# A change to a kernel

A Trainium2 kernel in raw Bass. Each change is traced through the code before it is run; then its result is given, and at the end why.

## The inputs

The reference program's inputs, by name, type and shape:

~~~text
x: float32 [50000, 128]
src: int32 [12500]
dst: int32 [12500]
edge_type_16: int32 [12500]
edge_weight: float32 [12500]
L0_gnn_pool_w: float32 [128, 128]
L0_gnn_pool_b: float32 [128]
L0_gnn_ln_pool_g: float32 [128]
L0_gnn_ln_pool_b: float32 [128]
L0_gnn_final_w: float32 [256, 128]
L0_gnn_final_b: float32 [128]
L0_gnn_ln_final_g: float32 [128]
L0_gnn_ln_final_b: float32 [128]
L0_gnn_coeff_raw: float32 []
L1_gnn_weight: float32 [9, 128, 128]
L1_gnn_comp: float32 [16, 8]
L1_gnn_bias: float32 [128]
~~~

## The kernel

This version passes the check below. Parts that the changes do not touch are left out, as marked.

~~~python
from contextlib import ExitStack
import concourse.bass as bass
from concourse import mybir
P = 128
CH = 4
SRC = CH
NB = 8
REL = 16
PARTS = 3
LN_EPS = 1e-5
# ... lines 11 to 16 stand in the diff
F32 = mybir.dt.float32
BF16 = mybir.dt.bfloat16
I32 = mybir.dt.int32
U32 = mybir.dt.uint32
U8 = mybir.dt.uint8
AX_X = mybir.AxisListType.X
def need(eng, sem, count):
    if isinstance(count, int) and count <= 0:
        return
    eng.wait_ge(sem, count)
class Chain:
# ... lines 28 to 33 left out
    def need(self, at):
        self.eng.wait_ge(self.sem, self.base + at)
    def link(self, ins):
        self.need(self.mark(ins))
# ... lines 38 to 55 left out
def gnn_kernel(nc, x, src_cols, dst_cols, dst_next_cols, dst_rows, dst_prev_rows, type_line,
               weight_cols, pool_w, pool_b, ln_pool_g, ln_pool_b, final_w, final_b, ln_final_g, ln_final_b,
               coeff_raw, weight, comp, bias, out):
    N, D = x.shape
    TILES = src_cols.shape[1]
    EP = TILES * P
    ROWS = CH * P
    DENSE = -(-N // ROWS)
    TAIL = (N - (DENSE - 1) * ROWS) // CH
    EDGE = -(-TILES // CH)
    GROUPS = DENSE + EDGE
    LAST_TILES = TILES - (EDGE - 1) * CH
    PAIRS = TILES // PAIR
    assert DENSE == TILES and D == P and (N - (DENSE - 1) * ROWS) % CH == 0 and TILES % PAIR == 0
    LAST_A = GROUPS + 6
    LOOP_A = 2 * SLOTS
    LOOP_A_END = LOOP_A + (DENSE - 2 - LOOP_A) // UNROLL * UNROLL
    LOOP_E = -(-(DENSE + 7) // SLOTS) * SLOTS
    LOOP_E_END = LOOP_E + (GROUPS - 1 - LOOP_E) // SLOTS * SLOTS
    PLAN_A = [(0, LOOP_A - 1, 0), (LOOP_A, LOOP_A_END - 1, UNROLL), (LOOP_A_END, LOOP_E - 1, 0),
              (LOOP_E, LOOP_E_END - 1, SLOTS), (LOOP_E_END, LAST_A, 0)]
# ... lines 77 to 81 left out
    mask_line = nc.dram_tensor("mask_line", [1, TILES * P], U8).ap()
    x_dst_table = nc.dram_tensor("x_dst_table", [P, TILES * D], F32).ap()
    with ExitStack() as ctx:
        def sb(name, shape, dt=F32):
            return ctx.enter_context(nc.sbuf_tensor(name, shape, dt))
        def sem(name):
            return ctx.enter_context(nc.semaphore(name))
        ident = sb("ident", [P, P])
        part_id = sb("part_id", [P, 1])
        row_mean = sb("row_mean", [P, 16])
# ... lines 92 to 98 stand in the diff
        comp_rest = sb("comp_rest", [PARTS * REL, 2, NB])
        comp_rep = sb("comp_rep", [PARTS * REL, NB, P], BF16)
# ... lines 101 to 106 stand in the diff
        dst_n = sb("dst_n", [P, TILES], I32)
        scat_i = sb("scat_i", [P, TILES], I32)
        same_next = sb("same_next", [P, TILES])
        e_scale = sb("e_scale", [P, TILES])
        e_weight = sb("e_weight", [P, TILES])
        inv_deg = sb("inv_deg", [P, TILES])
        same_prev = sb("same_prev", [P, EP], U8)
        onehot = sb("onehot", [PARTS * REL, EP], BF16)
        d_cur = sb("d_cur", [TILES, P], I32)
        d_prev = sb("d_prev", [TILES, P], I32)
        carry = sb("carry", [1, 3, P])
        carry_col = sb("carry_col", [TILES, 1])
        same_rows = sb("same_rows", [TILES, P], U8)
# ... lines 120 to 131 left out
        agg_all = sb("agg_all", [P, EDGE * CH, D])
        y_root = sb("y_root", [P, EDGE * CH * D])
        w_raw = y_root[:, 0:12 * D].rearrange("p (w d) -> p w d", w=12)
        zero = hp
        x1 = work[:, 0:2 * CH, :].rearrange("p (b c) d -> p b c d", b=2)
# ... lines 137 to 143 stand in the diff
            return y_root[0:PARTS, (20 + k) * D:(20 + k) * D + n * D // 2].bitcast(BF16).rearrange("p (v d) -> p v d", v=n)
        seg = agg_now[0:TILES, :, :, :].rearrange("p b c d -> p (b c) d")
        prod = work[:, :, :].rearrange("p (b m t) d -> p b m t d", b=2, m=NB)
        sums = agg_now[:, 0, :, :].rearrange("p (b t) d -> p b t d", b=2)
        y_rows = agg_now[:, 1, :, :].rearrange("p (b t) d -> p b t d", b=2)
        ps = ctx.enter_context(nc.psum_tensor("ps", [P, 8, 512], F32))
        def banks(a, n):
            return ps[:, a:a + n, :].rearrange("p b n -> p (b n)")
        XT, H = banks(0, 2), [banks(2, 1), banks(3, 1)]
        HD, HG = H
        VT, HE, PT = banks(4, 1), ps[:, 5, 0:D], ps[:, 5, D:2 * D]
        Y = [banks(6, 1), banks(7, 1)]
# ... lines 156 to 165 stand in the diff
            return [sem(f"{name}{j}") for j in range(n)]
        rows_in, dst_in, src_in = sems("rows_in", SLOTS), sems("dst_in", SLOTS), sems("src_in", SLOTS)
        dst_stored = sems("dst_stored", SLOTS)
        x1_stored, x1_scattered, out_stored = sems("x1_stored", 2), sems("x1_scattered", 2), sems("out_stored", 2)
        x1_in, out_scattered = sems("x1_in", SLOTS), sems("out_scattered", SLOTS)
        full = (DENSE - 1) * ROWS
        x_groups, x1_groups, out_groups = (
            t[0:full, :].rearrange("(g p c) d -> g p (c d)", p=P, c=CH) for t in (x, x1_table, out))
# ... lines 174 to 181 stand in the diff
        def is_group(c, k):
            return 0 <= c - k < GROUPS
        def is_dense(c, k):
            return 0 <= c - k < DENSE
        def pool_shares(c, k):
            return is_dense(c, k)
        def is_tile(c, k):
            return 0 <= c - k < TILES
# ... lines 190 to 194 left out
        def _(sp):
            def load(i, c):
                g, slot = SLOTS * i + c, c % SLOTS
                flat = rows[:, slot, 0:CH, :].rearrange("p c d -> p (c d)")
                if c == DENSE - 1:
                    into, of = flat[0:TAIL], x_tail
                elif c < DENSE:
                    into, of = flat, x_groups[g]
                elif c == GROUPS - 1:
                    into, of = flat[:, 0:LAST_TILES * D], x_dst_table[:, (g - DENSE) * CH * D:TILES * D]
                else:
                    into, of = flat, x_dst_table[:, bass.ds((g - DENSE) * CH * D, CH * D)]
                sp.dma_start(into, of).then_inc(rows_in[slot], 16)
            sp.dma_start(w_raw[:, W_TOP, :], final_w[0:D, :]).then_inc(S["first_in"], 16)
            load(0, 0)
            for tile, ap in ((d_cur, dst_rows), (d_prev, dst_prev_rows)):
                sp.dma_start(tile[:, :], ap).then_inc(S["rows_of_dst_in"], 16)
            sp.dma_start(w_raw[:, W_POOL, :], pool_w).then_inc(S["pool_in"], 16)
            def step(i, c):
                s = SLOTS * i + c
                b = c % 2
                if is_group(c, -1) and c + 1 < DENSE - 1 and c != 1:
                    need(sp, S["dve_v"], s - 2)
                    load(i, c + 1)
                if c == 0:
                    sp.wait_ge(S["mask_made"], 1)
                    sp.dma_start(mask_line.rearrange("o (t e) -> (o t) e", e=P), same_rows[:, :]).then_inc(S["mask_stored"], 16)
                    load(0, 2)
                    sp.wait_ge(S["mask_stored"], 16)
                    sp.dma_start(same_prev[:, :], mask_line.broadcast_to([P, EP])).then_inc(S["masks_in"], 16)
                if c == 1:
                    for w, ap in ((W_BOT, final_w[D:2 * D, :]), (W_ROOT, weight[NB])):
                        sp.dma_start(w_raw[:, w, :], ap).then_inc(S["rest_in"], 16)
                    sp.dma_start(w_raw[:, W_BASE:W_BASE + NB, :], weight[0:NB].rearrange("b k n -> k b n")) \
                        .then_inc(S["bases_in"], 16)
                if is_tile(c, 0):
                    slot = c % SLOTS
                    sp.wait_ge(dst_in[slot], 16 * since(i, c + SLOTS, slot, SLOTS))
                    sp.dma_start(x_dst_table[:, bass.ds(s * D, D)], x_dst[:, slot, :]).then_inc(dst_stored[slot], 16)
                if c + 1 in (DENSE, DENSE + 2):
                    for j in range(SLOTS):
                        sp.wait_ge(dst_stored[j], 16 * (len(range(j, TILES, SLOTS)) - (c + 1 == DENSE)))
# ... lines 237 to 250 stand in the diff
                    b_ = x1[:, b, :, :].rearrange("p c d -> p (c d)")
                    tail = c - 4 == DENSE - 1
                    sp.dma_start(x1_tail if tail else x1_groups[s - 4], b_[0:TAIL] if tail else b_) \
                        .then_inc(x1_stored[b], 16)
                if is_dense(c, 7):
                    sp.wait_ge(S["act_o"], s - 6)
                    b_ = outb[:, b, :, :].rearrange("p c d -> p (c d)")
                    tail = c - 7 == DENSE - 1
                    sp.dma_start(out_tail if tail else out_groups[s - 7], b_[0:TAIL] if tail else b_) \
                        .then_inc(out_stored[b], 16)
            run_steps(sp, PLAN_A, step)
        @block.gpsimd
        def _(pool):
            for tile, ap in ((src_i, src_cols), (dst_i, dst_cols)):
                pool.dma_start(tile[:, :], ap).then_inc(S["index_in"], 16)
# ... lines 266 to 271 stand in the diff
            pool.memset(carry[:, :, :], 0.0).then_inc(S["const_ready"], 1)
            pool.wait_ge(S["const_ready"], N_CONST)
            pool.affine_select(out=ident[:, :], in_=zero[:, :], compare_op=ALU.not_equal, fill=1.0, base=0,
                               pattern=[[-1, P]], channel_multiplier=1).then_inc(S["ident_ready"], 1)
            pool.wait_ge(S["index_in"], 16 * 2)
# ... lines 277 to 279 left out
            def by(columns, t):
                return bass.IndirectOffsetOnAxis(ap=columns[:, t:t + 1].bitcast(U32), axis=0)
# ... lines 282 to 290 left out
            def step(s):
                b = s % 2
                if pool_shares(s, 4):
# ... lines 294 to 297 left out
                    pool.tensor_scalar(x1[:, b, CH - 1, :], hn[:, (s - 4) % SLOTS, CH - 1, :],
                                       st[:, 7, ROOT - 1:ROOT], st[:, 3, CH - 1:CH], ALU.mult, ALU.add) \
# ... lines 300 to 302 left out
                if is_tile(s, 1):
                    pool.wait_ge(S["dve_te"], s)
                    q = pooled[:, b, :]
                    pool.tensor_tensor(q, q, vec_raw[:, BET_P, :], ALU.add).then_inc(S["pool_p"], 1)
                if is_dense(s, 1):
                    pool.wait_ge(S["dve_t"], s)
                    h = hn[:, (s - 1) % SLOTS, :, :]
                    pool.tensor_tensor(h, h, vec_raw[:, BET_F:BET_F + 1, :].broadcast_to([P, CH, D]),
                                       ALU.add).then_inc(S["pool_b"], 1)
                if is_tile(s, -2):
# ... lines 313 to 318 left out
                if is_group(s, 4) and not is_dense(s, 4):
                    d = s - 4 - DENSE
                    n = LAST_TILES if s - 4 == GROUPS - 1 else CH
                    if d == 0:
                        pool.wait_ge(S["scat_ready"], 1)
                        for j in range(2):
                            pool.wait_ge(x1_stored[j], 16 * (DENSE // 2))
# ... lines 326 to 332 left out
            for b, n in ((0, n_even), (1, EDGE - n_even)):
                short = (GROUPS + 3) % 2 == b
                pool.wait_ge(x1_scattered[b], 16 * (n * CH - (CH - LAST_TILES) * short))
            for j in range(2):
                pool.wait_ge(out_stored[j], 16 * (DENSE // 2))
# ... lines 338 to 344 left out
            def step_c(s):
                if s + 2 < PAIRS:
                    need(pool, S["pe_g"], s - 1)
# ... lines 348 to 359 left out
        def _(pe):
            pe.wait_ge(S["ident_ready"], 1)
            pe.wait_ge(S["const_ready"], N_CONST)
            def step(i, c):
                s = SLOTS * i + c
                slot, b = c % SLOTS, c % 2
                def dense_products(bank, bias_row, w, edge):
                    pe.matmul(bank, ones3[:, :], bias3[:, bias_row, :], start=True, stop=False,
                              skip_group_check=True)
                    for m in range(CH):
                        last = pe.matmul(bank[:, cols(m, m + 1)], xT[:, 1 - b, m, :], w_cen[:, w, :],
                                         start=False, stop=not edge, skip_group_check=True)
                        if edge:
                            last = pe.matmul(bank[:, cols(m, m + 1)], agg_now[:, 1 - b, m, :],
                                             w_cen[:, W_BOT, :], start=False, stop=True, skip_group_check=True)
# ... lines 375 to 382 stand in the diff
                    dense_products(HD, 0, W_TOP, 0).then_inc(S["pe_b"], 1)
                elif is_group(c, 1):
                    pe.wait_ge(S["act_a"], s)
                    pe.wait_ge(S["dve_h"], DENSE)
                    pe.wait_ge(S["dve_t"], s - 2)
                    dense_products(H[1 - b], 0, W_TOP, True).then_inc(S["pe_b"], 1)
                if is_tile(c, 2):
# ... lines 390 to 392 left out
                if c == 1:
                    pe.wait_ge(S["setup_dve"], 2)
                if is_tile(c, 1):
                    pe.matmul(HE, xT[:, 1 - b, SRC, :], w_cen[:, W_POOL, :],
# ... lines 397 to 403 stand in the diff
                    if is_tile(c, 0):
                        pe.wait_ge(src_in[slot], 16 * since(i, c + SLOTS, slot, SLOTS))
                    for m in range(CH + 1 if is_tile(c, 0) else CH):
# ... lines 407 to 413 stand in the diff
                        pe.wait_ge(S["pool_x"], s - 4)
                    need(pe, S["act_c"], s - 5)
                    for m in range(CH):
                        last = pe.transpose(VT[:, cols(m, m + 1)], x1[:, 1 - b, m, :], ident[:, :])
                    last.then_inc(S["pe_c"], 1)
# ... lines 419 to 431 stand in the diff
                pe.matmul(GT[0:1, P:P + TILES], seg[:, 2, P - 1:P], ident[0:TILES, 0:TILES], start=True, stop=True) \
                    .then_inc(S["deg_pe"], 1)
            def carries():
                pe.wait_ge(S["deg_dve"], 2)
                pe.matmul(GT[0:TILES, 0:1], carry[0:1, 2, 0:TILES], one[0:1, 0:1], start=True, stop=True) \
                    .then_inc(S["deg_pe"], 1)
# ... lines 438 to 449 stand in the diff
                if 0 <= c - 2 < PAIRS:
                    pe.wait_ge(S["dve_prod"], PAIR * (s - 1))
                    need(pe, S["dve_sum"], s - 4)
                    for m in range(NB):
                        last = pe.matmul(MT[b][:, 0:PAIR * D], w_cen[:, W_BASE + m, :],
                                         prod[:, b, m, :, :].rearrange("p t d -> p (t d)"),
                                         start=(m == 0), stop=(m == NB - 1))
                    last.then_inc(S["pe_m"], 1)
                if c < PAIRS:
                    need(pe, S["act_g"], s)
                    pe.wait_ge(x1_in[slot], 16 * PAIR * since(i, c + SLOTS, slot, SLOTS))
                    for n in range(PAIR):
                        last = pe.transpose(GT[:, cols(n, n + 1)], rows[:, slot, n, :], ident[:, :])
                    last.then_inc(S["pe_g"], 1)
                def coefficients(n):
                    if c < PAIRS:
                        need(pe, S["dve_prod"], PAIR * (s - 1) + n + 1)
                        for m in range(NB):
                            last = pe.matmul(CB[n][:, cols(m, m + 1)], comp_rep[:, m, :],
                                             onehot[:, bass.ds((s * PAIR + n) * P, P)], start=True, stop=True,
                                             skip_group_check=True)
# ... lines 471 to 481 left out
        def _(act):
            vectors = (final_b, bias, pool_b, ln_final_g, ln_final_b, ln_pool_g, ln_pool_b)
            def vector_in(v, landed):
                act.dma_start(vec_raw[:, v, :], vectors[v].broadcast_to([P, D])).then_inc(landed, 16)
            act.dma_start(soft[:, 0:1], coeff_raw.broadcast_to([P, 1])).then_inc(S["coeff_in"], 16)
# ... lines 487 to 495 left out
            nc.scalar.activation(soft[:, 3:4], soft[:, 2:3], ACT.Ln, bias=1.0).then_inc(S["soft_act"], 1)
            nc.scalar.activation(soft[:, 6:7], soft[:, 2:3], ACT.Sqrt)
            def later_loads():
                vector_in(1, S["rest_in"])
                act.dma_start(dst_n[:, :], dst_next_cols).then_inc(S["edges_in"], 16)
                for k in range(PARTS):
                    act.dma_start(comp_raw[k * REL:(k + 1) * REL, :], comp).then_inc(S["edges_in"], 16)
            def step(i, c):
                s = SLOTS * i + c
                b = c % 2
                if is_group(c, 0):
                    act.wait_ge(S["pe_a"], s + 1)
                    need(act, S["pe_b"], s - 1)
                    if is_dense(c, 2):
                        act.wait_ge(S["pe_bg"], s - 1)
                    n = CH + 1 if is_tile(c, 0) else CH
                    if not is_dense(c, 0):
                        act.wait_ge(S["dve_scan"], TILES - 2 if c < DENSE + 2 else TILES)
                        nc.scalar.copy(agg_now[:, b, :, :], agg_all[:, bass.ds((s - DENSE) * CH, CH), :])
                    nc.scalar.copy(xT[:, b, 0:n, :].rearrange("p c d -> p (c d)"), XT[:, cols(0, n)]) \
                        .then_inc(S["act_a"], 1)
                if c == 0:
                    later_loads()
                if 1 <= c <= GROUPS + 3:
# ... lines 520 to 522 left out
                    if pool_shares(c, 5):
                        act.wait_ge(S["pool_x"], s - 4)
                    if is_group(c, 8):
                        act.wait_ge(S["act_o"], s - 7)
                    nc.scalar.activation(st[:, 7, :], st[:, 6, :], ACT.Sqrt).then_inc(S["act_q"], 1)
# ... lines 528 to 534 stand in the diff
                    if is_dense(c, 6):
                        act.wait_ge(x1_stored[b], 16 * since(i, c, 4 + b, 2))
                    elif is_group(c, 6):
                        act.wait_ge(x1_scattered[b], 16 * CH * since(i, c, DENSE + 4 + (b + DENSE + 4) % 2, 2))
                    for m in range(CH - pool_shares(c, 4)):
                        last = nc.scalar.activation(x1[:, b, m, :], hn[:, (c - 4) % SLOTS, m, :], ACT.Identity,
                                                    bias=st[:, 3, m:m + 1], scale=st[:, 7, RES + m:RES + m + 1])
                    last.then_inc(S["act_x"], 1)
                if is_dense(c, 6):
                    act.wait_ge(S["pe_d"], s - 5)
                    need(act, S["dve_q"], s - 1)
                    for m in range(CH):
                        last = nc.scalar.activation(junk[:, b, m, :], Y[b][:, cols(m, m + 1)], ACT.Square,
                                                    accum_out=ysq[:, b, m:m + 1])
                    last.then_inc(S["act_y"], 1)
                if is_dense(c, 7):
# ... lines 551 to 553 left out
                    for m in range(CH):
                        last = nc.scalar.activation(outb[:, b, m, :], Y[1 - b][:, cols(m, m + 1)], ACT.Copy,
                                                    scale=st[:, 7, ROOT + m:ROOT + m + 1])
                    last.then_inc(S["act_o"], 1)
                elif is_group(c, 7):
                    act.wait_ge(S["pe_d"], s - 6)
                    nc.scalar.copy(y_root[:, bass.ds((s - 7 - DENSE) * CH * D, CH * D)], Y[1 - b]) \
                        .then_inc(S["act_o"], 1)
            run_steps(act, PLAN_A, step)
            def step_c(i, c):
                s = SLOTS * i + c
                b = c % 2
                if c < PAIRS:
                    act.wait_ge(S["pe_g"], s + 1)
                    need(act, S["dve_prod"], PAIR * (s - 1))
                    nc.scalar.copy(xT[:, b, 0:PAIR, :].rearrange("p c d -> p (c d)"), GT[:, 0:PAIR * D]) \
                        .then_inc(S["act_g"], 1)
# ... lines 571 to 583 left out
        def _(dve):
# ... lines 585 to 588 left out
            def centre(to, of, mean):
                n = to.shape[1]
                own.link(dve.tensor_reduce(mean, of, AX_X, ALU.add))
                own.link(dve.tensor_scalar(mean, mean, 1.0 / D, None, ALU.mult))
                own.mark(dve.tensor_tensor(to, of, mean.unsqueeze(2).broadcast_to([P, n, D]), ALU.subtract))
            dve.wait_ge(S["const_ready"], N_CONST)
            for k in (1, 2):
                own.mark(dve.tensor_scalar(part_mask[:, 0, k:k + 1], part_id[:, :], float(k), -1.0, ALU.is_ge, ALU.mult))
            def comp_masks():
                own.mark(dve.tensor_scalar(part_mask[:, 1, 0:1], part_id[:, :], float(REL), None, ALU.is_lt))
                own.mark(dve.tensor_scalar(part_mask[:, 1, 2:3], part_id[:, :], float(2 * REL), None, ALU.is_ge))
                own.link(dve.tensor_scalar(part_mask[:, 1, 1:2], part_id[:, :], float(REL), None, ALU.is_ge))
                own.link(dve.tensor_tensor(part_mask[:, 1, 1:2], part_mask[:, 1, 1:2], part_mask[:, 1, 2:3],
                                           ALU.subtract))
            def split3(value, parts, rem, masks, n):
                own.link(dve.tensor_copy(parts[0], value))
                own.link(dve.tensor_tensor(rem[0], value, parts[0], ALU.subtract))
                own.link(dve.tensor_copy(parts[1], rem[0]))
                own.link(dve.tensor_tensor(rem[1], rem[0], parts[1], ALU.subtract))
                own.link(dve.tensor_copy(parts[2], rem[1]))
                own.link(dve.tensor_scalar(rem[0], parts[0], masks[0:n, 0:1], None, ALU.mult))
                for k in range(1, PARTS):
                    own.link(dve.scalar_tensor_tensor(rem[0], parts[k], masks[0:n, k:k + 1], rem[0],
                                                      ALU.mult, ALU.add))
            def split_bias(n):
                whole, less, last = (bias_rows(k, n) for k in range(3))
                high, mid = (bias_halves(k, n) for k in range(2))
                own.link(dve.tensor_copy(high, whole))
                own.link(dve.scalar_tensor_tensor(less, high, part_mask[0:PARTS, 0, 1:2], whole, ALU.mult, ALU.add))
                own.link(dve.tensor_copy(mid, less))
                own.link(dve.scalar_tensor_tensor(last, mid, part_mask[0:PARTS, 0, 2:3], less, ALU.mult, ALU.add))
                return last
            def spread_bias(v, row):
                return dve.tensor_copy(bias3[:, v, :].rearrange("p (c d) -> p c d", c=CH),
                                       row.broadcast_to([PARTS, CH, D]))
            dve.wait_ge(S["coeff_in"], 16)
            own.link(dve.tensor_scalar(soft[:, 4:5], soft[:, 0:1], -1.0, None, ALU.mult))
            dve.tensor_tensor(soft[:, 1:2], soft[:, 0:1], soft[:, 4:5], ALU.max).then_inc(S["soft_dve"], 1)
            dve.wait_ge(S["first_in"], 16 * 3)
            centre(vec_cen[:, 0:1, :], vec_raw[:, 0:1, :], row_mean[:, 12:13])
            centre(w_cen[:, 0:1, :], w_raw[:, 0:1, :], row_mean[:, 0:1])
            own.link(dve.tensor_copy(bias_rows(0, 2)[:, 0, :], vec_cen[0:PARTS, 0, :]))
            own.mark(dve.tensor_tensor(bias_rows(0, 2)[:, 1, :], vec_cen[0:PARTS, 0, :], vec_raw[0:PARTS, GAM_F, :],
                                       ALU.mult))
# ... lines 633 to 639 stand in the diff
            centre(vec_cen[:, 2:3, :], vec_raw[:, 2:3, :], row_mean[:, 14:15])
            own.link(dve.tensor_reduce(row_mean[:, 1:2], w_raw[:, 1:2, :], AX_X, ALU.add))
            own.link(dve.tensor_scalar(row_mean[:, 1:2], row_mean[:, 1:2], 1.0 / D, None, ALU.mult))
            dve.tensor_tensor(w_cen[:, 1:2, :], w_raw[:, 1:2, :], row_mean[:, 1:2].unsqueeze(2).broadcast_to([P, 1, D]),
                              ALU.subtract).then_inc(S["setup_dve"], 1)
            dve.wait_ge(S["soft_act"], 2)
            dve.wait_ge(S["e_weight_in"], 16)
            own.link(dve.tensor_scalar(soft[:, 5:6], soft[:, 0:1], 0.0, soft[:, 3:4], ALU.max, ALU.add))
            own.link(dve.tensor_scalar(e_scale[:, :], e_weight[:, :], soft[:, 5:6], 1.0, ALU.mult, ALU.add))
            same, pos, run, deg = (seg[:, k, :] for k in (0, 1, 2, 3))
            def runs_in_rows():
                own.link(dve.tensor_tensor(same, d_cur[:, :], d_prev[:, :], ALU.is_equal))
                own.mark(dve.tensor_tensor_scan(run, same, same, 1.0, ALU.mult, ALU.min))
                own.link(dve.tensor_copy(deg, same))
                own.link(dve.memset(deg[:, 0:1], 0.0))
                dve.tensor_tensor_scan(pos, deg, deg, 0.0, ALU.mult, ALU.add).then_inc(S["deg_dve"], 1)
            def bottom_and_root():
# ... lines 657 to 665 stand in the diff
                own.mark(dve.tensor_scalar(carry[:, 0, 0:TILES], GT[0:1, 0:TILES], 1.0, None, ALU.add))
                own.link(dve.tensor_copy(carry[:, 1, 0:TILES], GT[0:1, P:P + TILES]))
                dve.tensor_tensor_scan(carry[:, 2, 1:TILES], carry[:, 1, 0:TILES - 1], carry[:, 0, 0:TILES - 1], 0.0,
                                       ALU.mult, ALU.add).then_inc(S["deg_dve"], 1)
            def inverse_degrees():
                dve.wait_ge(S["deg_pe"], 2)
                own.link(dve.tensor_copy(carry_col[:, :], GT[0:TILES, 0:1]))
                own.link(dve.scalar_tensor_tensor(pos, run, carry_col[:, 0:1], pos, ALU.mult, ALU.add))
                own.link(dve.tensor_scalar(deg, pos, 1.0, None, ALU.add))
                dve.reciprocal(seg[:, 4, :], deg).then_inc(S["deg_dve"], 1)
            def degree_columns():
                dve.wait_ge(S["deg_pe"], 3)
                dve.tensor_copy(inv_deg[:, :], GT[:, 0:TILES]).then_inc(S["deg_dve"], 1)
                dve.wait_ge(S["index_in"], 16 * 2)
                dve.wait_ge(S["edges_in"], 16 * (1 + PARTS))
# ... lines 681 to 686 stand in the diff
            def basis_coefficients():
# ... lines 688 to 703 stand in the diff
                at = own.mark(dve.tensor_tensor(st[:, 0, a:b], me, mo, ALU.subtract))
                own.mark(dve.scalar_tensor_tensor(st[:, 1, a:b], m2e, D * LN_EPS, m2o, ALU.add, ALU.add))
                return at
            def spread(a, b):
                return own.mark(dve.scalar_tensor_tensor(st[:, 2, a:b], st[:, 0, a:b], 0.25, st[:, 0, a:b],
                                                         ALU.mult, ALU.mult))
            def variance(a, b):
                return own.mark(dve.scalar_tensor_tensor(st[:, 5, a:b], st[:, 1, a:b], 1.0 / D, st[:, 2, a:b],
                                                         ALU.mult, ALU.add))
            dve.wait_ge(S["vectors_in"], 16 * 3)
# ... lines 714 to 719 stand in the diff
                    for m in range(CH):
                        last = own.mark(dve.bn_stats(bn[:, m, :], bank[:, cols(m, m + 1)])) if m < CH - 1 \
                            else dve.bn_stats(bn[:, m, :], bank[:, cols(m, m + 1)]).then_inc(S["dve_h"], 1)
                if is_tile(c, 1):
                    dve.wait_ge(S["pe_e"], s)
                    hp_at = own.mark(dve.scalar_tensor_tensor(hp[:, :], HE, e_scale[:, bass.ds(s - 1, 1)],
                                                              vec_cen[:, 2, :], ALU.mult, ALU.add))
                if is_tile(c, 2):
                    if c == 2:
                        dve.wait_ge(S["masks_in"], 16)
                    dve.wait_ge(S["pe_cp"], s - 1)
                    need(dve, S["dve_scan"], s - 2)
                    first = 0.0 if c == 2 else agg_line[:, bass.ds((s - 2) * P - 1, 1)]
                    dve.tensor_tensor_scan(agg_line[:, bass.ds((s - 2) * P, P)], same_prev[:, bass.ds((s - 2) * P, P)],
                                           PT, first, ALU.mult, ALU.max).then_inc(S["dve_scan"], 1)
                if is_tile(c, 1):
                    own.need(hp_at)
                    own.mark(dve.bn_stats(bn[:, SRC, :], hp[:, :]))
                def residual_sum():
                    h = hn[:, (c - 2) % SLOTS, :, :].rearrange("p c d -> p (c d)")
                    dve.scalar_tensor_tensor(
                        h, h, 0.0, rows[:, (c - 2) % SLOTS, 0:CH, :].rearrange("p c d -> p (c d)"),
                        ALU.max, ALU.add).then_inc(S["dve_v"], 1)
                stats_at = own.count
                if is_group(c, 2) and not is_dense(c, 2):
                    h = hn[:, (c - 2) % SLOTS, :, :]
                    dve.wait_ge(S["dve_t"], s - 1)
                    beta_at = own.mark(dve.tensor_tensor(
                        h, h, vec_raw[:, BET_F:BET_F + 1, :].broadcast_to([P, CH, D]), ALU.add))
# ... lines 749 to 755 left out
                if 1 <= c <= GROUPS + 3:
# ... lines 757 to 767 left out
                    if is_dense(c, 7):
                        dve.wait_ge(S["act_y"], s - 6)
                        own.mark(dve.tensor_scalar(st[:, 5, ROOT:ROOT + CH], ysq[:, 1 - b, :], 1.0 / D, LN_EPS,
                                                   ALU.mult, ALU.add))
# ... lines 772 to 779 left out
                if 1 <= c <= GROUPS + 3:
                    dve.wait_ge(S["act_q"], s)
                if is_group(c, 4):
                    dve.scalar_tensor_tensor(st[:, 3, 0:CH], st[:, 3, RES:ROOT], -0.5, st[:, 7, RES:ROOT],
                                             ALU.mult, ALU.mult).then_inc(S["dve_m"], 1)
                if is_tile(c, 1):
                    need(dve, S["pe_cp"], s - 2)
                    dve.scalar_tensor_tensor(pooled[:, b, :], hp[:, :], st[:, 7, SRC:SRC + 1],
                                             vec_raw[:, GAM_P, :], ALU.mult, ALU.mult).then_inc(S["dve_te"], 1)
# ... lines 789 to 794 left out
                if is_group(c, 1):
                    need(dve, S["act_x"], s - 4)
                    if is_dense(c, 1):
                        dve.wait_ge(S["pe_bg"], s)
                        last = dve.tensor_tensor(
                            hn[:, (c - 1) % SLOTS, :, :], HG.rearrange("p (c d) -> p c d", c=CH),
                            st[:, 7, 0:CH].unsqueeze(2).broadcast_to([P, CH, D]), ALU.mult)
                    for m in range(0 if is_dense(c, 1) else CH):
                        last = dve.scalar_tensor_tensor(hn[:, (c - 1) % SLOTS, m, :], H[1 - b][:, cols(m, m + 1)],
                                                        st[:, 7, m:m + 1], vec_raw[:, GAM_F, :],
                                                        ALU.mult, ALU.mult)
                        if m < CH - 1:
                            own.mark(last)
                    last.then_inc(S["dve_t"], 1)
# ... lines 809 to 816 stand in the diff
                b = c % 2
                last_pair = 0 <= c - 4 < PAIRS
                def product(n):
                    if 0 <= c - 1 < PAIRS:
                        dve.wait_ge(S["pe_cb"], PAIR * (s - 1) + n + 1)
                        if n == 0:
                            dve.wait_ge(S["act_g"], s)
                            need(dve, S["pe_m"], s - 3)
                        dve.tensor_tensor(prod[:, 1 - b, :, n, :], CB[n].rearrange("p (m d) -> p m d", m=NB),
                                          xT[:, 1 - b, n:n + 1, :].broadcast_to([P, NB, D]), ALU.mult) \
                           .then_inc(S["dve_prod"], 1)
                if last_pair:
                    dve.wait_ge(S["pe_s"], s - 3)
                    need(dve, S["act_out"], s - 5)
                    for n in range(PAIR):
                        t = (s - 4) * PAIR + n
                        last = dve.scalar_tensor_tensor(y_rows[:, b, n, :], ST[:, cols(n, n + 1)],
                                                        inv_deg[:, bass.ds(t, 1)], y_root[:, bass.ds(t * D, D)],
                                                        ALU.mult, ALU.add)
# ... lines 836 to 843 left out
                if 0 <= c - 3 < PAIRS:
# ... lines 845 to 848 left out
                    dve.tensor_tensor_scan(sums[:, 1 - b, :, :].rearrange("p t d -> p (t d)"),
                                           same_prev[:, bass.ds((s - 3) * PAIR * P, PAIR * P)],
                                           MT[1 - b][:, 0:PAIR * D], first, ALU.mult, ALU.add) \
# ... lines 852 to 862 left out
def kernel(x, src, dst, edge_type_16, edge_weight, L0_gnn_pool_w, L0_gnn_pool_b, L0_gnn_ln_pool_g,
# ... lines 864 to 869 left out
    N, E = x.shape[0], src.shape[0]
# ... lines 871 to 901 left out
~~~

## The check

Each version is built for the chip and then run in the instruction-level simulator with its race detector on. The run must end, and the outputs must be finite and agree with the reference within bounds. A version can fail by a data race, a semaphore race, a deadlock, NaN or inf, wrong values, a read of memory that it has not written, or a refusal by the build. The simulator fills memory that was never written with NaN and refuses most reads of bytes that still belong to an earlier tile.

## Change 1, to the kernel above

~~~diff
--- before.py
+++ after.py
@@ -11,6 +11,7 @@
 SKIP = 1 << 20
 SLOTS = 4
 UNROLL = 2 * SLOTS
+TYPE_TILES = 2 * SLOTS
 PAIR = 2
 ALU = mybir.AluOpType
 ACT = mybir.ActivationFunctionType
@@ -92,7 +93,7 @@
         w_cen = sb("w_cen", [P, 13, D])
         vec_raw = sb("vec_raw", [P, 7, D])
         vec_cen = sb("vec_cen", [P, 3, D])
-        bias3 = sb("bias3", [PARTS, 3, CH * D], BF16)
+        bias3 = sb("bias3", [PARTS, 2, CH * D], BF16)
         ones3 = sb("ones3", [PARTS, P], BF16)
         comp_raw = sb("comp_raw", [PARTS * REL, NB])
         comp_split = sb("comp_split", [PARTS * REL, PARTS, NB], BF16)
@@ -101,6 +102,7 @@
         part_mask = sb("part_mask", [P, 2, PARTS])
         rel_id = sb("rel_id", [PARTS * REL, 1])
         one = sb("one", [P, 1])
+        ones_sq = sb("ones_sq", [P, P])
         soft = sb("soft", [P, 7])
         src_i = sb("src_i", [P, TILES], I32)
         dst_i = sb("dst_i", [P, TILES], I32)
@@ -137,7 +139,7 @@
         x1T = work[:, 2 * CH:4 * CH, :].rearrange("p (b c) d -> p b c d", b=2)
         hn = work[:, 4 * CH:8 * CH, :].rearrange("p (b c) d -> p b c d", b=4)
         agg_line = agg_all[:, :, :].rearrange("p t d -> p (t d)")
-        types = agg_line.bitcast(I32)
+        types = y_root[0:PARTS * REL, 16 * D:16 * D + TYPE_TILES * P].bitcast(I32)
         def bias_rows(k, n):
             return y_root[0:PARTS, (12 + 2 * k) * D:(12 + 2 * k + n) * D].rearrange("p (v d) -> p v d", v=n)
         def bias_halves(k, n):
@@ -156,10 +158,10 @@
         CB = [banks(0, 2), banks(2, 2)]
         GT, MT, ST = banks(4, 1), [banks(5, 1), banks(6, 1)], banks(7, 1)
         names = ("first_in", "pool_in", "rest_in", "coeff_in", "e_weight_in", "vectors_in", "bases_in", "rows_of_dst_in", "index_in", "edges_in", "mask_made", "mask_stored",
-                 "masks_in", "types_in", "onehot", "const_ready", "ident_ready", "scat_ready",
+                 "masks_in", "types_in", "onehot", "comp_ready", "const_ready", "ident_ready", "scat_ready",
                  "setup_dve", "bases_dve", "soft_dve", "soft_act", "pe_a", "act_a", "pe_b", "pe_bg", "pe_e", "dve_h", "dve_q", "act_q", "dve_m",
                  "dve_t", "dve_te", "pool_b", "pool_p", "dve_v", "act_x", "pool_x", "pe_c", "pe_cp", "act_c", "dve_scan", "pe_d",
-                 "act_y", "act_o", "dve_own", "deg_dve", "deg_pe", "c_own", "pe_g", "act_g",
+                 "act_y", "act_o", "dve_own", "deg_dve", "deg_pe", "root_centred", "col_sums", "root_ready", "c_own", "pe_g", "act_g",
                  "pe_cb", "dve_prod", "pe_m", "dve_y", "dve_sum", "pe_s", "dve_r", "act_r", "act_out")
         S = {n: sem(n) for n in names}
         def sems(name, n):
@@ -174,8 +176,8 @@
         x_tail, x1_tail, out_tail = (t[full:N, :].rearrange("(p c) d -> p (c d)", c=CH) for t in (x, x1_table, out))
         W_TOP, W_POOL, W_BOT, W_ROOT, W_BASE, W_GAM = 0, 1, 2, 3, 4, 12
         GAM_F, BET_F, GAM_P, BET_P = 3, 4, 5, 6
-        N_CONST = 6
-        EARLY = (LOOP_E_END - DENSE) * CH * P
+        N_CONST = 7
+        TYPE_PARTS = -(-TILES // TYPE_TILES)
         RES, ROOT = CH + 1, 2 * CH + 1
         def cols(a, b):
             return slice(a * D, b * D)
@@ -237,14 +239,11 @@
                 if is_group(c, -1) and c + 1 >= DENSE - 1:
                     need(sp, S["dve_v"], s - 2)
                     load(i, c + 1)
-                if c == LOOP_E_END:
-                    sp.wait_ge(S["act_a"], c)
-                    sp.dma_start(types[0:PARTS * REL, 0:EARLY], type_line[:, 0:EARLY].broadcast_to([PARTS * REL, EARLY])) \
-                        .then_inc(S["types_in"], 16)
-                if c == GROUPS:
-                    sp.wait_ge(S["act_a"], GROUPS)
-                    sp.dma_start(types[0:PARTS * REL, EARLY:EP], type_line[:, EARLY:EP].broadcast_to([PARTS * REL, EP - EARLY])) \
-                        .then_inc(S["types_in"], 16)
+                if c % TYPE_TILES == 0 and is_tile(c, 0):
+                    n = min(TYPE_TILES, TILES - c) if c + TYPE_TILES > LOOP_A_END else TYPE_TILES
+                    need(sp, S["onehot"], s // SLOTS if isinstance(s, int) else i + c // SLOTS)
+                    sp.dma_start(types[:, 0:n * P], type_line[:, bass.ds(s * P, n * P)]
+                                 .broadcast_to([PARTS * REL, n * P])).then_inc(S["types_in"], 16)
                 if is_dense(c, 4):
                     sp.wait_ge(S["act_x"], s - 3)
                     sp.wait_ge(S["pool_x"], s - 3)
@@ -266,6 +265,7 @@
             pool.memset(zero[:, :], 0.0).then_inc(S["const_ready"], 1)
             pool.memset(one[:, :], 1.0).then_inc(S["const_ready"], 1)
             pool.memset(ones3[:, :], 1.0).then_inc(S["const_ready"], 1)
+            pool.memset(ones_sq[:, :], 1.0).then_inc(S["const_ready"], 1)
             pool.iota(part_id[:, :], [[0, 1]], base=0, channel_multiplier=1,
                       allow_small_or_imprecise_dtypes=True).then_inc(S["const_ready"], 1)
             pool.memset(agg_all[:, TILES:EDGE * CH, :], 0.0).then_inc(S["const_ready"], 1)
@@ -375,8 +375,6 @@
                     return last
                 if c == 1:
                     pe.wait_ge(S["setup_dve"], 1)
-                if c == 6:
-                    pe.wait_ge(S["setup_dve"], 3)
                 if is_dense(c, 1):
                     pe.wait_ge(S["act_a"], s)
                     need(pe, S["dve_h"], s - 1)
@@ -397,7 +395,7 @@
                               start=True, stop=True).then_inc(S["pe_e"], 1)
                 if is_dense(c, 1):
                     need(pe, S["dve_t"], s - 1)
-                    dense_products(HG, 2, W_GAM, 0).then_inc(S["pe_bg"], 1)
+                    dense_products(HG, 1, W_GAM, 0).then_inc(S["pe_bg"], 1)
                 if is_group(c, 0):
                     need(pe, S["act_a"], s)
                     pe.wait_ge(rows_in[slot], 16 * since(i, c + SLOTS, slot, SLOTS))
@@ -407,7 +405,7 @@
                         last = pe.transpose(XT[:, cols(m, m + 1)], rows[:, slot, m, :], ident[:, :])
                     last.then_inc(S["pe_a"], 1)
                 if c == 5:
-                    pe.wait_ge(S["deg_dve"], 4)
+                    pe.wait_ge(S["root_ready"], 1)
                 if is_group(c, 5):
                     pe.wait_ge(S["act_x"], s - 4)
                     if pool_shares(c, 5):
@@ -419,13 +417,12 @@
                 if is_group(c, 6):
                     pe.wait_ge(S["act_c"], s - 5)
                     need(pe, S["act_o"], s - 7)
-                    pe.matmul(Y[b], ones3[:, :], bias3[:, 1, :], start=True, stop=False, skip_group_check=True)
                     for m in range(CH):
                         last = pe.matmul(Y[b][:, cols(m, m + 1)], x1T[:, 1 - b, m, :], w_cen[:, W_ROOT, :],
-                                         start=False, stop=True, skip_group_check=True)
+                                         start=True, stop=True, skip_group_check=True)
                     last.then_inc(S["pe_d"], 1)
-                if c in degree_products:
-                    degree_products[c]()
+                if c in beside:
+                    beside[c]()
             def ends():
                 pe.wait_ge(S["deg_dve"], 1)
                 pe.matmul(GT[0:1, 0:TILES], seg[:, 1, P - 1:P], ident[0:TILES, 0:TILES], start=True, stop=True)
@@ -438,12 +435,18 @@
             def to_columns():
                 pe.wait_ge(S["deg_dve"], 3)
                 pe.transpose(GT[:, 0:TILES], seg[:, 4, :], ident[0:TILES, 0:TILES]).then_inc(S["deg_pe"], 1)
-            degree_products = {1: ends, 2: carries, 3: to_columns}
+            def root_column_sums():
+                pe.wait_ge(S["deg_dve"], 4)
+                pe.wait_ge(S["root_centred"], 1)
+                pe.matmul(GT[:, 0:D], ones_sq[:, :], w_cen[:, W_ROOT, :], start=True, stop=True) \
+                    .then_inc(S["col_sums"], 1)
+            beside = {1: ends, 2: carries, 3: to_columns, 4: root_column_sums}
             run_steps(pe, PLAN_A, step)
             pe.wait_ge(S["act_o"], GROUPS)
             pe.wait_ge(S["dve_scan"], TILES)
             pe.wait_ge(S["dve_t"], GROUPS)
-            pe.wait_ge(S["onehot"], 2)
+            pe.wait_ge(S["onehot"], 2 * TYPE_PARTS)
+            pe.wait_ge(S["comp_ready"], 1)
             def step_c(i, c):
                 s = SLOTS * i + c
                 slot, b = c % SLOTS, c % 2
@@ -528,7 +531,8 @@
                 if is_group(c, 5):
                     act.wait_ge(S["pe_c"], s - 4)
                     need(act, S["pe_d"], s - 6)
-                    nc.scalar.copy(x1T[:, b, :, :].rearrange("p c d -> p (c d)"), VT).then_inc(S["act_c"], 1)
+                    nc.scalar.activation(x1T[:, b, :, :].rearrange("p c d -> p (c d)"), VT, ACT.Identity,
+                                         bias=one[:, 0:1]).then_inc(S["act_c"], 1)
                 if is_group(c, 4):
                     act.wait_ge(S["dve_m"], s - 3)
                     need(act, S["pe_c"], s - 5)
@@ -633,7 +637,7 @@
             own.link(dve.tensor_tensor(w_cen[:, W_GAM, :], w_cen[:, W_TOP, :], vec_raw[:, GAM_F, :], ALU.mult))
             first_bias = split_bias(2)
             own.mark(spread_bias(0, first_bias[:, 0:1, :]))
-            spread_bias(2, first_bias[:, 1:2, :]).then_inc(S["setup_dve"], 1)
+            spread_bias(1, first_bias[:, 1:2, :]).then_inc(S["setup_dve"], 1)
             dve.wait_ge(S["rows_of_dst_in"], 16 * 2)
             dve.tensor_tensor(same_rows[:, :], d_cur[:, :], d_prev[:, :], ALU.is_equal).then_inc(S["mask_made"], 1)
             dve.wait_ge(S["pool_in"], 16 * 2)
@@ -657,9 +661,21 @@
                 dve.wait_ge(S["rest_in"], 16 * 3)
                 own.link(dve.tensor_tensor(w_raw[:, W_ROOT, :], w_raw[:, W_ROOT, :], ident[:, :], ALU.add))
                 centre(vec_cen[:, 1:2, :], vec_raw[:, 1:2, :], row_mean[:, 13:14])
-                centre(w_cen[:, W_BOT:W_ROOT + 1, :], w_raw[:, W_BOT:W_ROOT + 1, :], row_mean[:, W_BOT:W_ROOT + 1])
-                own.link(dve.tensor_copy(bias_rows(0, 1)[:, 0, :], vec_cen[0:PARTS, 1, :]))
-                spread_bias(1, split_bias(1)).then_inc(S["setup_dve"], 1)
+                own.link(dve.tensor_reduce(row_mean[:, W_BOT:W_ROOT + 1], w_raw[:, W_BOT:W_ROOT + 1, :], AX_X, ALU.add))
+                own.link(dve.tensor_scalar(row_mean[:, W_BOT:W_ROOT + 1], row_mean[:, W_BOT:W_ROOT + 1], 1.0 / D, None,
+                                           ALU.mult))
+                dve.tensor_tensor(w_cen[:, W_BOT:W_ROOT + 1, :], w_raw[:, W_BOT:W_ROOT + 1, :],
+                                  row_mean[:, W_BOT:W_ROOT + 1].unsqueeze(2).broadcast_to([P, 2, D]),
+                                  ALU.subtract).then_inc(S["root_centred"], 1)
+            def root_with_bias():
+                dve.wait_ge(S["col_sums"], 1)
+                root = w_cen[:, W_ROOT, :]
+                own.link(dve.scalar_tensor_tensor(root, GT[:, 0:D], -1.0 / D, root, ALU.mult, ALU.add))
+                dve.scalar_tensor_tensor(root, vec_cen[:, 1, :], 1.0 / D, root, ALU.mult, ALU.add) \
+                    .then_inc(S["root_ready"], 1)
+            def degrees_and_root():
+                inverse_degrees()
+                bottom_and_root()
             K3 = PARTS * REL
             def tile_ends():
                 dve.wait_ge(S["deg_pe"], 1)
@@ -681,6 +697,9 @@
                 own.link(dve.tensor_tensor(same_next[:, :], dst_i[:, :], dst_n[:, :], ALU.is_equal))
                 dve.scalar_tensor_tensor(scat_i[:, :], same_next[:, :], float(SKIP), dst_i[:, :],
                                          ALU.mult, ALU.add).then_inc(S["scat_ready"], 1)
+            def columns_and_ids():
+                degree_columns()
+                relation_ids()
             def bases():
                 dve.wait_ge(S["bases_in"], 16)
                 centre(w_cen[:, W_BASE:W_BASE + NB, :], w_raw[:, W_BASE:W_BASE + NB, :], row_mean[:, 4:4 + NB])
@@ -688,16 +707,20 @@
                 comp_masks()
                 split3(comp_raw[:, :], [comp_split[:, k, :] for k in range(PARTS)],
                        [comp_rest[:, k, :] for k in range(2)], part_mask[:, 1, :], K3)
-                own.link(dve.tensor_copy(comp_rep[:, :, :], comp_rest[:, 0, :].unsqueeze(2).broadcast_to([K3, NB, P])))
+                dve.tensor_copy(comp_rep[:, :, :], comp_rest[:, 0, :].unsqueeze(2).broadcast_to([K3, NB, P])) \
+                    .then_inc(S["comp_ready"], 1)
+            def relation_ids():
                 own.link(dve.tensor_scalar(rel_id[:, :], part_mask[0:K3, 1, 1:2], -float(REL), part_id[0:K3, :],
                                            ALU.mult, ALU.add))
                 own.link(dve.scalar_tensor_tensor(rel_id[:, :], part_mask[0:K3, 1, 2:3], -float(2 * REL),
                                                   rel_id[:, :], ALU.mult, ALU.add))
-            def one_hot(a, z, loads):
-                dve.wait_ge(S["types_in"], 16 * loads)
-                dve.tensor_scalar(onehot[:, a:z], types[0:K3, a:z], rel_id[:, 0:1], None,
-                                  ALU.is_equal).then_inc(S["onehot"], 1)
-            beside = {0: runs_in_rows, 1: tile_ends, 2: inverse_degrees, 3: degree_columns, 4: bottom_and_root,
+            def one_hot(i, c):
+                s = SLOTS * i + c
+                n = min(TYPE_TILES, TILES - c) if c + TYPE_TILES > LOOP_A_END else TYPE_TILES
+                dve.wait_ge(S["types_in"], 8 * i + 16 * (c // TYPE_TILES + 1))
+                dve.tensor_scalar(onehot[:, bass.ds(s * P, n * P)], types[:, 0:n * P], rel_id[:, 0:1], None,
+                                  ALU.is_equal).then_inc(S["onehot"], 2)
+            beside = {0: runs_in_rows, 1: tile_ends, 2: degrees_and_root, 3: columns_and_ids, 4: root_with_bias,
                       5: bases, GROUPS + 3: basis_coefficients}
             def moments(a, b):
                 me, m2e, mo, m2o = (bn[:, a:b, k] for k in (1, 2, 4, 5))
@@ -714,6 +737,8 @@
             def step(i, c):
                 s = SLOTS * i + c
                 b = c % 2
+                if c % TYPE_TILES == SLOTS and is_tile(c, SLOTS):
+                    one_hot(i, c - SLOTS)
                 if is_group(c, 1):
                     dve.wait_ge(S["pe_b"], s)
                     bank = HD if is_dense(c, 1) else H[1 - b]
@@ -809,8 +834,6 @@
                 if c in beside:
                     beside[c]()
             run_steps(dve, PLAN_A, step, own, (15, 16))
-            one_hot(0, EARLY, 1)
-            one_hot(EARLY, EP, 2)
             own = Chain(dve, S["c_own"])
             def step_c(i, c):
                 s = SLOTS * i + c
~~~

### Trace

1. The hunks in order.
- `TYPE_TILES` = 8 is added.
- `bias3` shrinks from 3 rows to 2. `ones_sq` (512 bytes per partition) is added.
- `types` moves from `agg_line` to `y_root[0:48, 16D:24D]`.
- Semaphores `comp_ready`, `root_centred`, `col_sums` and `root_ready` appear.
- `N_CONST` goes 6 to 7. `EARLY` gives way to `TYPE_PARTS`.
- SP loads types in chunks of 8 tiles inside its steps.
- Pool memsets `ones_sq`.
- PE drops the `setup_dve` 3 wait, uses bias row 1 for HG, waits `root_ready` at c == 5, drops the bias matmul into Y, gains `root_column_sums` at step 4, and waits `onehot` 2 * TYPE_PARTS plus `comp_ready`.
- ACT copies VT with bias `one`.
- DVE rewrites `bottom_and_root`, adds `root_with_bias`, moves `relation_ids` to step 3, and calls `one_hot` inside steps.

2. Space and constants. `bias3` loses 512 bf16 = 1024 bytes and `ones_sq` adds 512, so the sum falls. Constants counted on Pool: `zero`, `one`, `ones3`, `ones_sq`, the iota, `agg_all`, `carry` = 7. This matches `N_CONST = 7`, and both PE and DVE wait for it.

3. Does `types` trample the bias scratch? `bias_rows(2, 2)` is columns 16D to 18D and `bias_halves` is 20D to 22D, on partitions 0 to 2, inside the new region. The first load is in SP step 0, after `sp.wait_ge(S["mask_made"], 1)`. That increment rides on the DVE `same_rows` instruction, which is queued after `spread_bias(1, first_bias[:, 1:2, :])`. The Trainium skill's TensorE and VectorE pages call the VectorE queue strict FIFO, and its PSUM page says engine-attached updates fire on instruction completion. The second `split_bias` is removed, so nobody uses that scratch later. The region ends at 24D. The scratch already needed 22D of `EDGE * CH * D`, a multiple of 4D, so 24D fits.

4. Does ACT overwrite `types` too early? `y_root` columns 16D to 20D are written at step DENSE + 11. That write waits `pe_d`, behind `act_c`, `pe_c`, `act_x` and `dve_m` of group DENSE + 4, issued by DVE at step DENSE + 8. The last `one_hot` is at step TILES + 3 or earlier. The `dve_m` line closes it.

5. Chunk counters.
- SP c = 0: need is 0, no wait. The load takes `types_in` to 16.
- DVE c = 4: `one_hot(0, 0)` waits 8 * 0 + 16 * 1 = 16 and raises `onehot` to 2.
- SP c = 8: `i + c // SLOTS` = 0 + 2 = 2, so chunk 0 has been read. DVE c = 12 passes 8 and waits 32.
- On the next trip of the loop of 8, SLOTS * i must be 8, so i = 2. SP waits 4 and DVE waits 16 + 32 = 48, with three loads issued.
- Last: `LOOP_A_END` is a multiple of 8 between DENSE - 9 and DENSE - 2, so one chunk or two follow it. `min(TYPE_TILES, TILES - c)` trims the last.

Each load waits for the preceding comparison, so at most one is in flight and no wait can be met by another load's partial count. PE's final `2 * TYPE_PARTS` matches.

6. Can SP and DVE block each other? SP step 8 needs DVE step 4. DVE step 4 needs the SP step 0 load and PE's earlier work. PE step 4 needs `deg_dve` 4 and `root_centred`, both given at DVE steps 2 and 3. DVE step 4 then waits `col_sums`, and PE step 5 waits `root_ready`. The chain runs forward without a cycle.

7. Root product. `GT` is bank 4, also VT. The sum matmul at PE step 4 precedes the first VT transpose at c == 5, which waits `root_ready`, raised after DVE has read `GT`. The degree columns there were read before `deg_dve` 4. In `scalar_tensor_tensor(root, GT[:, 0:D], ...)` only one tensor input is in PSUM, which is legal. The two updates are separated by `own.link`. Algebra: with x summing to 0, (x + 1) times (W - cs/D + b/D) gives xW + cs - cs + b = xW + b. `x1` is normalised with mean removed through `st[:, 3]`, so the identity holds.

8. Bottom weights. The removed `setup_dve` 3 wait covered `W_BOT` and `W_ROOT`. PE's wait for `root_ready` at c == 5 follows both writes, and the first edge use is at DENSE + 1. The ACT bias `one[:, 0:1]` is used behind `pe_c`, which follows PE's `const_ready` wait. Both close.

9. Who writes the inputs of `relation_ids`? At DVE step 3, `columns_and_ids` calls it, and its first instruction is `dve.tensor_scalar(rel_id[:, :], part_mask[0:K3, 1, 1:2], -float(REL), part_id[0:K3, :], ...)`. `part_id` comes from the iota. `part_mask[:, 0, 1:3]` is written at the start by `for k in (1, 2)`, but that is row 0. Row 1 is written in the function `comp_masks` alone, and the printed call is the first line of `basis_coefficients`.

10. When does `basis_coefficients` run? `beside` maps it to `GROUPS + 3`. Formerly the `rel_id` lines stood in that same function, after `comp_masks()`. Now they run at step 3. Is there another call between? The DVE setup from the definition of `comp_masks` to the start of `step` is printed in full across listing and diff, and contains none. The omitted pieces inside `step` are untouched by the diff, and no printed line suggests a mask call there. Lines 585 to 588 come before the definition.

11. Effect. At step 3, `part_mask[0:48, 1, 1:2]` and then `[0:48, 1, 2:3]` hold bytes no instruction has written, which the simulator fills with NaN. `rel_id` becomes NaN. `one_hot` compares every type with NaN and yields 0, so even if the run continued, the one-hot matrix would be empty and the basis coefficients zero. The masks written at `GROUPS + 3` come too late.

12. Remaining place: `comp_rep`. Its copy now raises `comp_ready`, which PE awaits before `step_c`. `split3` still has its masks, since `comp_masks()` precedes it there. That part closes.

13. Weighing. Ordering, chunk counts, memory reuse and the folded bias all hold. The moved `relation_ids` reads row 1 of `part_mask` before its only printed writer, on every schedule, since both are on DVE and fixed by step number. The forecast is failure at step 3 by a read of never-written memory. A NaN report from the same instruction is the next most likely name, and wrong values would follow if neither were caught.

Verdict before the run: it reads memory that it has not written, or goes out of bounds (chance of passing: 4 in 100).

### Result

The version read memory that it had not written, or went out of bounds.

~~~text
RuntimeError: Attempt to read data for sbuf tensor part_mask (id: 18) accessed memory that's uninitialized
~~~

## Trying a fix

Step 9 of the trace found it: `part_mask` in the message is row 1, column 1, read by `relation_ids` at step 3, while `comp_masks()` runs at GROUPS + 3. Moving that call to the head of `relation_ids` supplies row 1 for both users.

~~~diff
--- before.py
+++ after.py
@@ -705,5 +705,4 @@
                 centre(w_cen[:, W_BASE:W_BASE + NB, :], w_raw[:, W_BASE:W_BASE + NB, :], row_mean[:, 4:4 + NB])
             def basis_coefficients():
-                comp_masks()
                 split3(comp_raw[:, :], [comp_split[:, k, :] for k in range(PARTS)],
                        [comp_rest[:, k, :] for k in range(2)], part_mask[:, 1, :], K3)
@@ -711,4 +710,5 @@
                     .then_inc(S["comp_ready"], 1)
             def relation_ids():
+                comp_masks()
                 own.link(dve.tensor_scalar(rel_id[:, :], part_mask[0:K3, 1, 1:2], -float(REL), part_id[0:K3, :],
                                            ALU.mult, ALU.add))
~~~

The four mask instructions now precede both users, and the links inside `comp_masks` cover the two marked writes before `rel_id` reads them. `part_id` is ready since the wait for `const_ready`. Row 1 is not rewritten before `split3`. The own count rises by four at step 3, before LOOP_A = 8, which the chain likely absorbs. What remains is a fault that the stop hid, in the chunk counts or the folded bias; the trace closes both. Chance of passing: 87 in 100.

The patched version passed the check.

The passing run bears out the order of masks and readers in the simulator; the patched version was not run on a chip. The patch cures the fault and gives up no part of the change. The message names only `part_mask`: the row and column come from the code. That the chain absorbs four more marks was a guess at the left-out body of `Chain`. A call at the head of `columns_and_ids` would serve equally.

## Why change 1 failed

The deciding rule is that a tensor's bytes must be written before they are read. It comes from the check's description, and the order comes from the code. In the kernel before the change, the two `rel_id` instructions stood in `basis_coefficients` itself, after `comp_masks()`, and that protected them.

A chip would be harmed too: `rel_id` would be built from leftover SBUF bytes, and the one-hot comparisons would use it. The later masks do not rebuild it. This is not run on a chip.

The trace in hindsight. Steps 9 and 10 decided it, and both hold.

Step 3 took `mask_made`, on the later `same_rows` instruction, as proof that `spread_bias` had finished reading its scratch. The patched version keeps `types` over that scratch and passed with the race detector on, so the check accepts that order; it is no measurement of a chip. Step 3 also credits the strict FIFO order of the VectorE queue to the wrong second page: it stands on the Trainium skill's TensorE and PSUM pages.

The failing run said nothing of the chunk counts of step 5 or the root algebra of step 7. The patched version keeps those lines and passed. The NaN consequences in step 11 were not seen in a run, because the read itself was refused. Step 10 also leaned on left-out lines inside `step`; the message agrees with it.

To carry over. When a change moves instructions out of a late helper into an earlier step, list every operand they read, row by row, and find the writer that still runs before the new place.
